# A change to a kernel

A Trainium2 kernel in raw Bass. Each change is traced through the code before it is run; then its result is given, and at the end why.

## The inputs

From the reference program:

~~~python
kernel_name = 'mk_decoder_postln_d2_seqx_r4_00c96a'
~~~

The reference program's inputs, by name, type and shape:

~~~text
x: float32 [16, 256, 256]
ctx_1024: float32 [16, 256, 256]
itok_BxSx64_0_2047: int32 [16, 256, 64]
L0_attn_W_in: float32 [256, 1024]
L0_attn_conv_w: float32 [512, 4]
L0_attn_conv_b: float32 [512]
L0_attn_W_xproj: float32 [512, 96]
L0_attn_W_dt: float32 [64, 512]
L0_attn_b_dt: float32 [512]
L0_attn_A_log: float32 [512, 16]
L0_attn_Dp: float32 [512]
L0_attn_W_out: float32 [512, 256]
L0_xattn_W_q: float32 [256, 256]
L0_xattn_W_kv_down: float32 [128, 256]
L0_xattn_W_kv_up: float32 [512, 128]
L0_xattn_W_out: float32 [256, 256]
L0_ffn_ln1_g: float32 [256]
L0_ffn_ln1_b: float32 [256]
L0_ffn_w1: float32 [1024, 256]
L0_ffn_b1: float32 [1024]
L0_ffn_ln2_g: float32 [1024]
L0_ffn_ln2_b: float32 [1024]
L0_ffn_w2: float32 [256, 1024]
L0_ffn_b2: float32 [256]
L1_attn_head_mask: float32 [16]
L1_attn_qkv_w: float32 [768, 256]
L1_attn_qkv_b: float32 [768]
L1_attn_fc_w: float32 [256, 256]
L1_attn_fc_b: float32 [256]
L1_xattn_Wq: float32 [256, 1024]
L1_xattn_Wkv: float32 [256, 2048]
L1_xattn_Wo: float32 [1024, 256]
L1_xattn_bo: float32 [256]
L1_ffn_router_w: float32 [256, 8]
L1_ffn_w_gate: float32 [8, 256, 128]
L1_ffn_w_up: float32 [8, 256, 128]
L1_ffn_w_down: float32 [8, 128, 256]
L1_ffn_ws_gate: float32 [256, 256]
L1_ffn_ws_up: float32 [256, 256]
L1_ffn_ws_down: float32 [256, 256]
~~~

## The kernel

This version passes the check below. Parts that the changes do not touch are left out, as marked.

~~~python
from contextlib import ExitStack
import numpy as np
import concourse.bass as bass
from concourse import mybir
F32 = mybir.dt.float32
BF16 = mybir.dt.bfloat16
I32 = mybir.dt.int32
ALU = mybir.AluOpType
ACT = mybir.ActivationFunctionType
AX = mybir.AxisListType.X
P = 128
B, T, D = 16, 256, 256
TT = T // P
KD = D // P
DI, NS, TAPS, RANK = 512, 16, 4, 64
# ... lines 16 to 21 left out
VW = H * 17 + 16
# ... lines 23 to 44 left out
def at(i, per, n):
    return i * per + n
def merged(first, second, order):
    ahead, turns = order
    pieces = {"x": first, "y": second}
    next(first), next(second)
    for _ in range(ahead):
        next(first)
# ... lines 53 to 80 left out
RESIDENT = [
# ... lines 82 to 87 left out
    ("wq1", (P, KD, 512), F32), ("wk1", (P, KD, 512), F32), ("wv1", (P, KD, D), F32),
# ... lines 89 to 93 left out
def build(nc, dram, out):
    ctx = ExitStack()
    with ctx:
# ... lines 97 to 100 left out
        W = {name: sb(name, shape, dt) for name, shape, dt in RESIDENT}
        first = 0
        for name, shape in COLUMNS:
            n = int(np.prod(shape))
            W[name] = W["columns"][:, first:first + n]
            if len(shape) > 1:
                W[name] = W[name].rearrange("p (a b) -> p a b", b=shape[1])
            first += n
# ... lines 109 to 128 left out
        VP0, VP1 = sb("VP0", (P, TT, VW)), sb("VP1", (P, TT, VW))
        nm0, nm1 = sb("nm0", (P, TT, P)), sb("nm1", (P, TT, P))
# ... lines 131 to 160 left out
        def in_x(start, shape, dt=F32):
# ... lines 162 to 164 left out
        xc, zs, conv = in_x(EARLY, (M, T)), in_x(EARLY + 1024, (M, T)), in_x(EARLY + 2048, (M, T))
        taps = [in_x(EARLY + 3072 + 512 * k, (2, T)) for k in range(TAPS - 1)]
        yT, csb = in_x(2048, (M, T)), in_x(EARLY + 5120, (2, T))
        bsb = in_x(1536, (2, T))
        dtr = in_x(4096, (T,))
        sp_x, sp_e, sp_l = conv, in_x(EARLY + 3072, (M, T)), in_x(EARLY + 4096, (M, T))
        sp_u = in_x(0, (M, T))
        hbuf = [in_x(3328 + 512 * s, (2, T)) for s in range(HSLOTS)]
        dt_rep = [in_x(7436 + 256 * s, (T,)) for s in range(SLOTS)]
        dtx_rep = [in_x(9484 + 256 * s, (T,)) for s in range(SLOTS)]
        oh_hi, oh_lo = in_x(4352, (P, 32), BF16), in_x(10508, (P, 16), BF16)
        cnt = in_x(6400, (P, 16), BF16)
        ix = [in_x(4608 + 128 * s, (P,)) for s in range(6)]
        ixi = [a.bitcast(I32) for a in ix]
        hib, lob = in_x(11536, (P, 2), BF16), in_x(11664, (P, 2), BF16)
        fh, qb, qT, hn = in_x(0, (TT, FF)), in_x(2048, (TT, FF), BF16), in_x(3072, (KF, T), BF16), in_x(4096, (TT, D))
        fb1, ln2g, ln2b = in_x(7436, (FF,)), in_x(8460, (FF,)), in_x(9484, (FF,))
# ... lines 182 to 189 left out
        ps = ctx.enter_context(nc.psum_tensor("ps", [P, 8, 512], F32))
        def bank(n, a=None):
            ap = ps[:, n, :]
            return ap.rearrange("p (a b) -> p a b", a=a or 2)
# ... lines 194 to 198 left out
        wide_cross, wide_moe, down_cross, down_moe = (
            sem("wide_cross"), sem("wide_moe"), sem("down_cross"), sem("down_moe"))
# ... lines 201 to 212 left out
        pads, decay_ready, dbx, h_ready, hc_ready, y_ps, y_done = (
            sem("pads"), sem("decay_ready"), sem("dbx"), sem("h_ready"), sem("hc_ready"), sem("y_ps"), sem("y_done"))
# ... lines 215 to 227 left out
        gate_ps, up_ps, w_ps, gu_silu, moe_t, moe_h = (
            sem("gate_ps"), sem("up_ps"), sem("w_ps"), sem("gu_silu"), sem("moe_t"), sem("moe_h"))
        batch_done, mask_turned = sem("batch_done"), sem("mask_turned")
        b_sb, dbx_pool = sem("b_sb"), sem("dbx_pool")
        class Attention:
            def __init__(self, tag, base, masked=False, first_pair=0, VP=None, NM=None, place=None, other_keys=0):
                self.base, self.masked, self.first_pair = base, masked, first_pair
                self.VP, self.NM = VP, NM
                if place:
                    self.QT, self.KT = place(0, (4, T)), (place(1024, (4, T)), place(other_keys, (4, T)))
                    self.PT, self.junk = place(2048, (8, TT, T)), place(2048, (8, T))
                    self.OTu = self.QT
                    self.On, self.OT = place(6144, (TT, D)), place(6656, (KD, T))
                    self.ckvT = place(7168, (T,))
                    self.rinv = sb(tag + "_rinv", (P, TT, 4, 4))
                    self.oT_ps, self.norm = sem(tag + "_oT_ps"), sem(tag + "_norm")
                    self.on_ps, self.oT = sem(tag + "_on_ps"), sem(tag + "_oT")
                else:
                    self.kevac, self.rsum = sem(tag + "_kevac"), sem(tag + "_rsum")
                    self.ln, self.shift = sem(tag + "_ln"), sem(tag + "_shift")
                if masked:
                    self.weighed = sem(tag + "_weighed")
                self.proj = sem(tag + "_proj")
                self.evac = sem(tag + "_evac")
                self.vevac = sem(tag + "_vevac")
                self.s_ps = sem(tag + "_s_ps")
                self.rmax = sem(tag + "_rmax")
                self.shift_ps = sem(tag + "_shift_ps")
                self.shifted = sem(tag + "_shifted")
                self.sT_ps = sem(tag + "_sT_ps")
                self.probs = sem(tag + "_probs")
                self.pv = sem(tag + "_pv")
                self.o = sem(tag + "_o")
            def pair_bank(self, u):
# ... lines 262 to 268 stand in the diff
        block = ctx.enter_context(nc.Block())
        @block.sync
        def _(sp):
            def store_rows(i, what, src, half):
                rows = scratch[i % 2, what][:, 512 * half:512 * half + 512]
                return sp.dma_start(rows, src[:, 2 * half:2 * half + 2].rearrange("p m t -> p (m t)"))
            def spread_rows(i, what, k, dst):
                m, e, j = k // 8, k // 4 % 2, k % 4
                first = 32 * j + 16 * e
                rows = scratch[i % 2, what][first:first + 16, T * m:T * m + T]
                return sp.dma_start(dst, rows.unsqueeze(1).to_broadcast([16, 8, T]))
            def load_x(i):
                sp.dma_start(xh[:, i % 2], dram["x"][i].rearrange("a p d -> p a d")).then_inc(x_loaded, 16)
            def load_xT(i):
                sp.dma_start(xTx[:], dram["xT"][i].rearrange("a p d -> p a d")).then_inc(xT_loaded, 16)
            def load_choices(i):
                sp.dma_start(idx[:], dram["idx"][i]).then_inc(idx_loaded, 16)
            def load_ctx(i):
                sp.dma_start(ctxT[:, i % 2], dram["ctxT"][i].rearrange("a p d -> p a d")).then_inc(ctx_loaded[i % 2], 16)
            def load_wide_cross():
                for dst, name in ((wq2, "wq2"), (wk2, "wk2"), (wv2, "wv2")):
                    sp.dma_start(dst, dram[name]).then_inc(wide_cross, 16)
            def load_wide_moe():
                for dst, name in ((wgate, "wgate"), (wup, "wup")):
                    sp.dma_start(dst, dram[name]).then_inc(wide_moe, 16)
            def first_half(i):
# ... lines 295 to 343 left out
                if i + 1 < B:
                    sp.wait_ge(digit_step, at(i, DIGIT_STEPS, DIGIT_STEPS))
                    load_choices(i + 1)
                    sp.wait_ge(att0.proj, at(i, 4, 4))
                    load_xT(i + 1)
            def second_half(i):
                yield
                if i + 2 < B:
                    sp.wait_ge(att2.proj, at(i, 12, 8))
                    load_ctx(i + 2)
                yield
                sp.wait_ge(att2.proj, at(i, 12, 12))
# ... lines 356 to 392 left out
        def _(pe):
# ... lines 394 to 402 left out
            def counted(i, first, last):
                for r in range(first, last):
# ... lines 405 to 454 left out
                              dtr[0:RANK + 2 * NS, :], start=True, stop=True)
                last.then_inc(xdbl, 1)
                yield
                for half in range(2):
                    last = mm(bank(2)[:, half, :], W["rep"][0:RANK + 2 * NS, half, :],
                              dtr[0:RANK + 2 * NS, :], start=True, stop=True)
                last.then_inc(xdbl, 1)
            def mamba(i):
                yield from counts_by_key(i)
                for n in range(UNITS // 4):
                    yield
                    if n == 0:
                        pe.wait_ge(dt_x, at(i, 2, 1))
                        if i:
                            pe.wait_ge(X.sum_read, at(i - 1, 3, 3))
                    if n == 4:
                        pe.wait_ge(y_done, at(i, 2, 1))
                    pe.wait_ge(hc_ready, at(i, UNITS, 4 * n + 4))
                    m, e = n // 2 % 2, n % 2
                    for half in range(2):
                        for j in range(4):
                            last = mm(bank(0)[32 * j:32 * j + 32, m, :], W["sely"][:, e, :],
# ... lines 477 to 485 stand in the diff
            def latent(i):
                yield
                if i == 0:
                    pe.wait_ge(w_rest, 16 * (len(RESIDENT) - FIRST))
                pe.wait_ge(ctx_loaded[i % 2], at(i // 2, 16, 16))
                for k in range(KD):
# ... lines 492 to 498 stand in the diff
                for tt in range(TT):
                    last = mm(bank(3)[:, tt, :], att0.ckvT[:, tt * P:(tt + 1) * P], W["wv0"][:], start=True, stop=True)
# ... lines 501 to 514 stand in the diff
                b0 = a.base
# ... lines 516 to 525 stand in the diff
                        for own in (True, False):
                            for j in range(2):
                                r = slice(64 * j, 64 * j + 64)
                                rows, first = (mask, 0) if own else (mask_other, 64)
                                mm(ps[:, b + j, :], W["identb"][r, first:first + P], rows[r].rearrange("p q k -> p (q k)"),
                                   start=own, stop=False)
                    for qt in range(TT):
                        for j in range(2):
                            r = slice(64 * j, 64 * j + 64)
                            last = mm(ps[:, b + j, qt * T:(qt + 1) * T], a.QT[r, t, qt * P:(qt + 1) * P], a.KT[u % 2][r, t, :],
                                      start=not a.masked, stop=not a.masked or qt == TT - 1)
                    last.then_inc(a.s_ps, 1)
                yield
                pe.wait_ge(a.rmax, at(i, 8, 8))
                for qt in range(TT):
                    last = tr(ps[:, b0, qt * P:(qt + 1) * P], a.NM[:, qt, :], W["ident"][:])
                last.then_inc(a.shift_ps, 1)
                yield
                pe.wait_ge(a.shifted, i + 1)
                ready = a.weighed if a.masked else a.probs
                def scores(n):
                    t, e = n // 4, n % 4 // 2
                    if n >= 2:
                        pe.wait_ge(a.probs, at(i, 16, n - 1))
                    for kt in range(TT):
                        for j in range(2):
                            r = slice(64 * j, 64 * j + 64)
                            last = mm(ps[:, a.sT_bank(n + j), kt * T:(kt + 1) * T], a.KT[e][r, t, kt * P:(kt + 1) * P],
                                      a.QT[r, t, :], start=True, stop=True)
# ... lines 555 to 595 left out
            def ffn(i):
# ... lines 597 to 635 left out
                for tt, b in enumerate((3, 2)):
                    yield
                    if more and tt == 0:
                        pe.wait_ge(cnt_sb, at(i + 1, 4, 2))
                    pe.wait_ge(f_q, at(i, 4, tt + 3))
                    for k in range(KF):
                        last = tr(ps[:, b, :].bitcast(BF16).rearrange("p (k t) -> p k t", t=P)[:, k, :],
                                  qb[:, tt, k * P:(k + 1) * P], W["identb"][:, 0:P])
                    last.then_inc(f_qT_ps, 1)
                for tt in range(TT):
                    yield
                    if more and tt == 0:
                        pe.wait_ge(dt_x, at(i + 1, 2, 1))
                    pe.wait_ge(f_qT, at(i, 3, tt + 2))
                    for k in range(KF):
                        last = mm(bank(0)[:, tt, :], qT[:, k, tt * P:(tt + 1) * P], w2q[:, k, :],
                                  start=(k == 0), stop=(k == KF - 1))
                last.then_inc(X.sum_ps, 1)
                if more:
                    yield from c_and_b(i + 1)
                    yield from counted(i + 1, 2, 4)
                    yield from counts_turned(i + 1)
                else:
                    yield from [None] * 4
            def self_attention(i):
                yield
# ... lines 662 to 668 stand in the diff
                            last = mm(bank(first + t // 2)[:, t % 2, :], w[:, k, t * P:(t + 1) * P], xTy[:, k, :],
                                      start=(k == 0), stop=(k == KD - 1))
                    last.then_inc(att1.proj, 1)
                yield
                pe.wait_ge(att1.vevac, at(i, 2, 1))
                for tt in range(TT):
                    for k in range(KD):
                        last = mm(bank(4)[:, tt, :], xTy[:, k, tt * P:(tt + 1) * P], W["wv1"][:, k, :],
# ... lines 677 to 683 stand in the diff
                yield
                pe.wait_ge(wide_cross, at(i, 48, 48))
                pe.wait_ge(ctx_loaded[i % 2], at(i // 2, 16, 16))
                for n, b in enumerate((5, 6, 7, 5)):
                    yield
                    if n == 3:
                        pe.wait_ge(a.kevac, at(i, 4, 1))
                    for t in (2 * n, 2 * n + 1):
                        for k in range(KD):
                            last = mm(bank(b)[:, t % 2, :], wk2[:, k, t * P:(t + 1) * P], ctxT[:, i % 2, k, :],
                                      start=(k == 0), stop=(k == KD - 1))
                    last.then_inc(a.proj, 1)
                for n, b in enumerate((6, 7, 5, 6)):
                    yield
                    if n < 3:
                        pe.wait_ge(a.kevac, at(i, 4, n + 2))
                    else:
                        pe.wait_ge(a.vevac, at(i, 4, 1))
                    for k in range(KD):
                        last = mm(ps[:, b, :], ctxT[:, i % 2, k, n // 2 * P:(n // 2 + 1) * P],
                                  wv2[:, k, n % 2 * 512:(n % 2 + 1) * 512], start=(k == 0), stop=(k == KD - 1))
                    last.then_inc(a.proj, 1)
# ... lines 706 to 726 stand in the diff
                        for g in range(2):
                            r = slice(64 * g, 64 * g + 64)
                            last = mm(ps[:, a.pair_bank(u) + g, qt * T:(qt + 1) * T], QT2[r, u, qt * P:(qt + 1) * P],
                                      KT2[r, u, :], start=True, stop=True)
                    last.then_inc(a.s_ps, 1)
                yield
                pe.wait_ge(a.shift, i + 1)
                turned_shift = ps[:, 4, 0:P].bitcast(BF16)
                for qt in range(TT):
                    last = tr(turned_shift[:, qt * P:(qt + 1) * P], shiftb[:, qt, :], W["identb"][:, 0:P])
                last.then_inc(a.shift_ps, 1)
                yield
                pe.wait_ge(a.shifted, i + 1)
                def scores(n):
                    t = n // 2
                    both = [(slice(64 * g, 64 * g + 64), a.sT_bank(n + g)) for g in range(2)]
                    if n >= 2:
                        pe.wait_ge(a.probs, at(i, 16, n - 1))
                    for r, b in both:
                        mm(bank(b), W["selx"][r, t, :], shiftT[r, :].unsqueeze(1).to_broadcast([64, TT, T]),
                           start=True, stop=False)
                    for kt in range(TT):
                        for r, b in both:
                            last = mm(ps[:, b, kt * T:(kt + 1) * T], KT2[r, t, kt * P:(kt + 1) * P], QT2[r, t, :],
                                      start=False, stop=kt == TT - 1)
                            if kt == TT - 1:
                                last.then_inc(a.sT_ps, 1)
                def times_v(t):
                    pe.wait_ge(a.probs, at(i, 16, 2 * t + 2))
                    if t >= 2 and t % 2 == 0:
                        pe.wait_ge(a.o, at(i, 4, t // 2))
                    for kt in range(TT):
                        for g in range(2):
                            n, h = 2 * t + g, 8 * g + t
                            last = mm(ps[64 * g:64 * g + 64, 4, t % 2 * T:(t % 2 + 1) * T],
                                      VV[:, kt, 64 * h:64 * h + 64], PT64[:, n % WSLOTS, kt, :],
                                      start=(kt == 0), stop=(kt == TT - 1))
                    last.then_inc(a.pv, 1)
                for n in range(0, 16, 2):
                    yield
                    scores(n)
                    if n >= 4:
                        yield
                        times_v(n // 2 - 2)
                yield
                times_v(6)
# ... lines 773 to 783 stand in the diff
            def moe(i):
                yield
                x_transposed(Y, Y.x_ready, at(i, 2, 2), at(i, 3, 3), 7, xh[:, i % 2])
                for tt in range(TT):
                    for k in range(KD):
                        last = mm(ps[:, 6, tt * E:(tt + 1) * E], xTy[:, k, tt * P:(tt + 1) * P], W["router"][:, k, :],
                                  start=(k == 0), stop=(k == KD - 1))
                last.then_inc(r_ps, 1)
                def tiles(c):
                    return (8, 9) if c == 0 else (2 * c - 2, 2 * c - 1)
                def gate_or_up(c, b, w):
                    for j, f in enumerate(tiles(c)):
                        for k in range(KD):
                            last = mm(bank(b)[:, j, :], w[:, k, f * P:(f + 1) * P], xTy[:, k, :],
                                      start=(k == 0), stop=(k == KD - 1))
                    return last
                def weights(c, b):
                    for j, e in enumerate(tiles(c)):
                        last = mm(bank(b)[:, j, :], W["selx"][:, e, :], wT[:], start=True, stop=True)
                    return last
                yield
                pe.wait_ge(wide_moe, at(i, 32, 32))
                gate_or_up(0, 4, wgate).then_inc(gate_ps, 1)
# ... lines 807 to 823 left out
                yield
                pe.wait_ge(gu_silu, at(i, 5, 2))
                gate_or_up(2, 6, wgate).then_inc(gate_ps, 1)
                yield
                pe.wait_ge(moe_t, at(i, 5, 2))
                gate_or_up(2, 7, wup).then_inc(up_ps, 1)
                weights(2, 4).then_inc(w_ps, 1)
                yield
                pe.wait_ge(moe_h, at(i, 4, 1))
                gate_or_up(3, 5, wgate).then_inc(gate_ps, 1)
                yield
                pe.wait_ge(gu_silu, at(i, 5, 3))
                gate_or_up(3, 6, wup).then_inc(up_ps, 1)
                yield
                pe.wait_ge(moe_t, at(i, 5, 3))
                weights(3, 7).then_inc(w_ps, 1)
                pe.wait_ge(moe_h, at(i, 4, 2))
                gate_or_up(4, 4, wgate).then_inc(gate_ps, 1)
                yield
                pe.wait_ge(gu_silu, at(i, 5, 4))
                gate_or_up(4, 5, wup).then_inc(up_ps, 1)
                yield
                pe.wait_ge(moe_t, at(i, 5, 4))
# ... lines 847 to 858 stand in the diff
            def all_first():
                pe.wait_ge(w_front, 16 * FRONT)
                pe.wait_ge(xT_loaded, 16)
                pe.wait_ge(setup_v, 5)
                for n in range(3):
                    projected(0, n)
                for _ in counted(0, 0, 4):
                    pass
                pe.wait_ge(cnt_sb, 4)
                projected(0, 3)
                pe.wait_ge(quant_v, 2)
                pe.wait_ge(w_first, 16 * (FIRST - FRONT))
                mm(ps[:, 4, 0:2], W["ones"][:], wscale[:, 0:2], start=True, stop=True).then_inc(setup_t, 1)
                for piece in (low_rank, c_and_b, counts_turned):
                    for _ in piece(0):
                        pass
                for i in range(B):
                    yield from mamba(i)
                    yield from latent(i)
                    yield from ffn(i)
            def all_second():
                for i in range(B):
                    yield from self_attention(i)
# ... lines 882 to 885 left out
        def _(act):
# ... lines 887 to 896 left out
            def rstd_guess_of(S, i, c, n):
# ... lines 898 to 900 left out
                f(S.rstd[:], S.lnv[:], ACT.Exp, scale=-0.5).then_inc(S.rstd_guess, 1)
            def xT_copy(S, dst, b, nth):
                act.wait_ge(S.xT_ps, nth)
                f(dst[:], bank(b), ACT.Copy).then_inc(S.xT_ready, 1)
            def count_copy(i, r):
                act.wait_ge(cnt_ps, at(i, 4, r + 1))
                f(cnt[0:32, 32 * r:32 * r + 32, :], ps[0:32, 3, :].rearrange("p (q l) -> p q l", l=16),
                  ACT.Copy).then_inc(cnt_sb, 1)
            def conv_products(i, half):
# ... lines 910 to 912 left out
                for j in range(2):
                    m = 2 * half + j
                    f(conv[:, m, :], bank(half)[:, j, :], ACT.Identity, bias=W["convb"][:, m:m + 1],
                      scale=W["convw"][:, m, TAPS - 1:TAPS])
                    for k in range(TAPS - 1):
                        late = TAPS - 1 - k
                        last = f(taps[k][:, j, late:T], bank(half)[:, j, 0:T - late], ACT.Copy,
                                 scale=W["convw"][:, m, k:k + 1])
# ... lines 921 to 929 left out
            def dt_rank(i):
                act.wait_ge(xdbl, at(i, 3, 1))
                f(dtr[0:RANK + 2 * NS, :], ps[0:RANK + 2 * NS, 0, 0:T], ACT.Copy).then_inc(dtr_sb, 1)
            def c_copy(i):
                act.wait_ge(xdbl, at(i, 3, 2))
                f(csb, bank(1), ACT.Copy).then_inc(c_sb, 1)
                act.wait_ge(xdbl, at(i, 3, 3))
                f(bsb, bank(2), ACT.Copy).then_inc(b_sb, 1)
            def softplus_parts(i, half):
# ... lines 939 to 947 left out
                f(sp_e[:, ms], sp_e[:, ms], ACT.Exp, scale=-1.0).then_inc(dt_exp, 1)
                act.wait_ge(dt_exp, at(i, 2, half + 1))
                f(sp_l[:, ms], sp_e[:, ms], ACT.Ln, bias=onec[:, 0:1]).then_inc(dt_ln, 1)
            def mamba(i, c, before):
# ... lines 952 to 954 left out
                    before.close()
                for k in range(UNITS):
                    yield
                    table(EXP_LN)
                    act.wait_ge(rep_dt[k % SLOTS], at(i, 64, 16 * (k // SLOTS + 1)))
                    if k < 2:
                        act.wait_ge(pads, at(i, 2, k + 1))
                    if k >= 2:
                        act.wait_ge(h_ready, at(i, UNITS, k - 1))
                    for half in range(2):
                        last = f(ps[:, 1 + 2 * (k % 2), half * T + 1:(half + 1) * T], dt_rep[k % SLOTS][:, 1:T], ACT.Exp,
                                 scale=aneg[:, k, half:half + 1])
                    last.then_inc(decay_ready, 1)
            def latent(i, c):
                yield
                act.wait_ge(att0.proj, at(i, 4, 1))
                f(att0.ckvT, ps[:, 3, 0:T], ACT.Copy).then_inc(att0.evac, 1)
                yield
                rstd_guess_of(X, i, c, 1)
                yield
                act.wait_ge(att0.proj, at(i, 4, 2))
                for t, b in enumerate((0, 0, 2, 2)):
# ... lines 977 to 983 stand in the diff
                yield
# ... lines 985 to 991 stand in the diff
                b0 = a.base
                def output(t):
                    act.wait_ge(a.pv, at(i, 4, t + 1))
                    f(a.OTu[:, t, :], bank(b0)[:, t % 2, :], ACT.Copy).then_inc(a.o, 1)
                for n in range(16):
                    yield
                    table(EXP_LN)
                    act.wait_ge(a.sT_ps, at(i, 16, n + 1))
                    if n >= 8 and n % 4 == 0:
                        act.wait_ge(a.pv, at(i, 4, n // 4 - 1))
                    f(a.PT[:, n % 8].rearrange("p k q -> p (k q)"), ps[:, a.sT_bank(n), :], ACT.Exp).then_inc(a.probs, 1)
                    if n >= 9 and n % 4 == 1:
                        output(n // 4 - 2)
                yield
                output(2)
                yield
                output(3)
                yield
                act.wait_ge(a.on_ps, i + 1)
                f(a.OT, bank(b0 + 3), ACT.Copy).then_inc(a.oT, 1)
            def ffn(i, c):
                more = i + 1 < B
# ... lines 1014 to 1025 left out
                f(qT[:, 0:KD, :], ps[:, 3, :].bitcast(BF16).rearrange("p (k t) -> p k t", t=T)[:, 0:KD, :],
                  ACT.Copy).then_inc(f_qT, 1)
# ... lines 1028 to 1041 left out
                yield
                if more:
                    dt_rank(i + 1)
                for half in range(2):
                    yield
                    if more:
                        softplus_parts(i + 1, half)
                    yield
                    if more:
                        count_copy(i + 1, half)
                for tt, b in enumerate((3, 2)):
                    yield
                    act.wait_ge(f_qT_ps, at(i, 3, tt + 2))
                    f(qT[:, :, tt * P:(tt + 1) * P], ps[:, b, :].bitcast(BF16).rearrange("p (k t) -> p k t", t=P),
                      ACT.Copy).then_inc(f_qT, 1)
                yield
                if more:
                    c_copy(i + 1)
                for r in (2, 3):
                    yield
                    if more:
                        count_copy(i + 1, r)
            def self_attention(i, c):
# ... lines 1065 to 1076 stand in the diff
                for n, b in enumerate((5, 6, 7, 5)):
                    yield
                    act.wait_ge(a.proj, at(i, 12, n + 1))
                    f(KT2[:, 2 * n:2 * n + 2, :], bank(b), ACT.Copy).then_inc(a.kevac, 1)
                    if n == 0:
                        yield
                        rstd_guess_of(Y, i, c, 1)
                for n, b in enumerate((6, 7, 5, 6)):
                    yield
                    act.wait_ge(a.proj, at(i, 12, n + 5))
# ... lines 1087 to 1093 stand in the diff
                def output(j):
                    act.wait_ge(a.pv, at(i, 8, 2 * j + 2))
                    f(OT2[:, 2 * j:2 * j + 2, :], bank(4), ACT.Copy).then_inc(a.o, 1)
                for u in range(8):
                    yield
                    table(EXP_LN)
                    act.wait_ge(a.rmax, at(i, 8, u + 1))
                    if u >= 2:
                        act.wait_ge(a.rsum, at(i, 8, u - 1))
                    for qt in range(TT):
                        for g in range(2):
                            last = f(junk2[:, 4 * (u % 2) + 2 * qt + g], ps[:, a.pair_bank(u) + g, qt * T:(qt + 1) * T], ACT.Exp,
                                     bias=rmax[:, qt, g, u:u + 1], accum_out=rsum[:, qt, g, u:u + 1])
                    last.then_inc(a.rsum, 1)
                yield
                table(EXP_LN)
                act.wait_ge(a.rsum, at(i, 8, 8))
                f(rsum[:], rsum[:], ACT.Ln).then_inc(a.ln, 1)
                yield
                act.wait_ge(a.shift_ps, i + 1)
                f(shiftT[:], ps[:, 4, 0:P].bitcast(BF16), ACT.Copy).then_inc(a.shifted, 1)
                for n in range(16):
                    yield
# ... lines 1117 to 1129 left out
            def moe(i, c):
# ... lines 1131 to 1138 left out
                for n, b in enumerate((4, 6, 6, 5, 4)):
# ... lines 1140 to 1145 left out
                    if n == 1:
                        yield
                        act.wait_ge(wT_ps, i + 1)
                        f(wT[:], ps[:, 4, 0:P].bitcast(BF16), ACT.Copy).then_inc(wT_sb, 1)
# ... lines 1150 to 1212 left out
        def _(v):
# ... lines 1214 to 1218 left out
            def constants():
# ... lines 1220 to 1229 left out
                for buf, value in ((VP0, 1.0), (VP1, 1.0), (nm0, 0.0), (nm1, 0.0), (shiftb, 0.0), (wsplit, 0.0)):
# ... lines 1231 to 1352 left out
            def mamba(i, c, before, dt_steps):
# ... lines 1354 to 1367 left out
                def gate(pair):
# ... lines 1369 to 1374 left out
                    tt_(yT[:, 2 * pair:2 * pair + 2, :], zs[:, 2 * pair:2 * pair + 2, :], y, ALU.mult).then_inc(y_done, 1)
# ... lines 1376 to 1394 left out
                        yield
                    if k % 4 == 3:
                        v.wait_ge(dbx_pool, at(i, UNITS // 4, k // 4 + 1))
                    else:
                        v.wait_ge(dbx, at(i, 24, k // 4 * 3 + k % 4 + 1))
                    v.wait_ge(decay_ready, at(i, UNITS, k + 1))
                    nc.vector.tensor_tensor_scan(flat(hbuf[k % HSLOTS]), ps[:, 1 + 2 * (k % 2), :], flat(hbuf[k % HSLOTS]),
                                                 0.0, ALU.mult, ALU.add).then_inc(h_ready, 1)
                    if k == 18:
                        gate(0)
                yield
                gate(1)
                for k in range(TAPS - 1):
                    nc.vector.memset(taps[k][:, :, 0:TAPS - 1 - k], 0.0)
                v.wait_ge(x_loaded, at(i, 16, 16))
                yield from residual_norm(X, i, c, 1, 1, bank(1), X.x_ready)
            def latent(i, c):
                yield from narrow_attention(i, c, att0, None)
                yield from residual_norm(X, i, c, 2, 2, bank(0), X.x_ready)
            def narrow_attention(i, c, a, copy_values):
                b0 = a.base
                at_nm = a.NM.rearrange("p q (g r) -> p g q r", r=32)
                for u in range(8):
                    t, b = u // 2, a.pair_bank(u)
                    yield
                    v.wait_ge(a.s_ps, at(i, 8, u + 1))
                    last = nc.vector.tensor_reduce(at_nm[:, u % 2::2, :, 16 + t],
                                                   ps[:, b:b + 2, :].rearrange("p g (q k) -> p g q k", k=T),
                                                   AX, ALU.max, negate=True)
                    last.then_inc(a.rmax, 1)
                    if u == 0 and copy_values:
                        copy_values()
                yield
                v.wait_ge(a.shift_ps, i + 1)
                tt_(a.QT, a.QT, ps[:, b0, 0:T].unsqueeze(1).to_broadcast([P, 4, T]), ALU.add).then_inc(a.shifted, 1)
                if a.masked:
                    for n in range(16):
                        yield
                        v.wait_ge(a.probs, at(i, 16, n + 1))
                        stt(a.PT[:, n % 8], a.PT[:, n % 8], 4.0, cntk[:], ALU.min, ALU.mult).then_inc(a.weighed, 1)
                yield
                for qt in range(TT):
                    v.wait_ge(a.oT_ps, at(i, 2, qt + 1))
                    o = ps[:, b0 + 1 + qt, :].rearrange("p (t g r) -> p t g r", g=4, r=32)
                    c.link(nc.vector.reciprocal(a.rinv[:, qt], o[:, :, :, 16]))
                    tt_(a.On[:, qt, :].rearrange("p (g t d) -> p t g d", g=4, t=4), o[:, :, :, 0:16],
                        a.rinv[:, qt].unsqueeze(3).to_broadcast([P, 4, 4, 16]), ALU.mult).then_inc(a.norm, 1)
            def ffn(i, c, next_steps):
                x = xh[:, i % 2]
                yield
                v.wait_ge(X.x_ready, at(i, 3, 2))
                yield from normalised(X, i, c, 3, x, hn, D, W["ln1g"][:], W["ln1b"][:])
                for tt in range(TT):
                    c.did(scaled(X, x, hn, tt, W["ln1g"][:], W["ln1b"][:]))
                c.settle()
                yield from quantised(i, c, hn, D, 2)
                yield
# ... lines 1452 to 1473 left out
                    yield from dt_half(next_steps, i + 1, 0)
                else:
                    yield from [None] * 2
                for r in (2, 3):
                    yield
                    if i + 1 < B:
                        one_hots(r)
                yield
                c.link(tt_(x, x, W["fb2"][:].unsqueeze(1).to_broadcast([P, TT, D]), ALU.add))
            def ffn_end(i):
                x = xh[:, i % 2]
                c = Chain(v, end_step, i, END_STEPS)
                v.wait_ge(X.sum_ps, at(i, 3, 3))
                for tt in range(TT):
                    last = stt(x[:, tt, :], bank(0)[:, tt, :], small[:, 4, tt:tt + 1], x[:, tt, :], ALU.mult, ALU.add)
                last.then_inc(X.sum_read, 1)
                v.wait_ge(X.sum_read, at(i, 3, 3))
                yield from normalised(X, i, c, 5, x, x, D)
                for tt in range(TT):
                    last = scaled(X, x, x, tt)
                last.then_inc(X.x_ready, 1)
                c.close()
# ... lines 1496 to 1502 stand in the diff
                last.then_inc(att1.vevac, 1)
                def self_values():
                    v.wait_ge(att1.proj, at(i, 3, 3))
                    for t in range(TT):
                        last = tt_(heads(VP1)[:, t], bank(4)[:, t, :].rearrange("p (h d) -> p h d", d=16),
                                   W["vb1"][:].rearrange("p (h d) -> p h d", d=16), ALU.add)
                    last.then_inc(att1.vevac, 1)
                yield from narrow_attention(i, c, att1, self_values)
                c.link(tt_(x, x, W["ob1"][:].unsqueeze(1).to_broadcast([P, TT, D]), ALU.add))
                yield from residual_norm(Y, i, c, 1, 1, bank(4), Y.x_ready)
            def cross_attention(i, c):
                a = att2
                x = xh[:, i % 2]
                for u in range(8):
                    yield
                    v.wait_ge(a.s_ps, at(i, 8, u + 1))
                    b = a.pair_bank(u)
                    nc.vector.tensor_reduce(rmax[:, :, :, u].rearrange("p q g -> p g q"),
                                            ps[:, b:b + 2, :].rearrange("p g (q k) -> p g q k", k=T),
                                            AX, ALU.max, negate=True).then_inc(a.rmax, 1)
                part = lambda n: shiftb[:].rearrange("p q (g r) -> p q g r", r=64)[:, :, :, 8 * n:8 * n + 8]
                yield
# ... lines 1525 to 1533 left out
            def moe(i, c):
# ... lines 1535 to 1565 left out
                for n in range(5):
# ... lines 1567 to 1577 left out
                    tt_(mhT[:, f0:f0 + 2, :], t1[:, n % 2], bank(ws[n]), ALU.mult).then_inc(moe_h, 1)
# ... lines 1579 to 1616 left out
def layouts(a):
# ... lines 1618 to 1670 left out
    return {
# ... lines 1672 to 1687 left out
        "wq1": tiles(heads16(qkv[:, 0].reshape(D, D).T)), "wk1": tiles(heads16(qkv[:, 1].reshape(D, D).T)),
# ... lines 1689 to 1711 left out
~~~

## The check

Each version is built for the chip and then run in the instruction-level simulator with its race detector on. The run must end, and the outputs must be finite and agree with the reference within bounds. A version can fail by a data race, a semaphore race, a deadlock, NaN or inf, wrong values, a read of memory that it has not written, or a refusal by the build. The simulator fills memory that was never written with NaN and refuses most reads of bytes that still belong to an earlier tile.

## Change 1, to the kernel above

~~~diff
--- before.py
+++ after.py
@@ -262,7 +262,7 @@
                 return self.base + 2 * ((u + self.first_pair) % 2)
             def sT_bank(self, n):
                 return self.base + 1 + n % 3
-        att0 = Attention("lat", 0, True, 0, VP0, nm0, in_x, 10508)
+        att0 = Attention("lat", 0, True, 1, VP0, nm0, in_x, 10508)
         att1 = Attention("self", 4, False, 1, VP1, nm1, in_y, 7424)
         att2 = Attention("cross", 4)
         heads = lambda vp: vp[:, :, 0:17 * H].rearrange("p t (h d) -> p t h d", d=17)[:, :, :, 0:16]
@@ -477,9 +477,10 @@
                                       hbuf[(4 * n + j) % HSLOTS][:, half, :], start=(e + half == 0), stop=(e + half == 2))
                     last.then_inc(y_ps, 1)
                 yield
-                pe.wait_ge(y_done, at(i, 2, 2))
                 for tt in range(TT):
                     for m in range(M):
+                        if tt == 0 and m == 2:
+                            pe.wait_ge(y_done, at(i, 2, 2))
                         last = mm(bank(1)[:, tt, :], yT[:, m, tt * P:(tt + 1) * P], W["wout"][:, m, :],
                                   start=(m == 0), stop=(m == M - 1))
                 last.then_inc(X.sum_ps, 1)
@@ -492,7 +493,7 @@
                     last = mm(ps[:, 3, 0:T], W["wdown0"][:, k, :], ctxT[:, i % 2, k, :], start=(k == 0), stop=(k == KD - 1))
                 last.then_inc(att0.proj, 1)
                 yield
-                pe.wait_ge(att0.evac, at(i, 3, 1))
+                pe.wait_ge(att0.evac, at(i, 5, 1))
                 for t, b in enumerate((0, 0, 2, 2)):
                     last = mm(bank(b)[:, t % 2, :], W["wk0"][:, t * P:(t + 1) * P], att0.ckvT, start=True, stop=True)
                 last.then_inc(att0.proj, 1)
@@ -501,14 +502,15 @@
                 last.then_inc(att0.proj, 1)
                 yield
                 x_transposed(X, X.x_ready, at(i, 3, 1), i + 1, 1, xh[:, i % 2])
-                pe.wait_ge(att0.evac, at(i, 3, 2))
                 for t, b in enumerate((1, 1, 0, 0)):
+                    if t == 2:
+                        pe.wait_ge(att0.evac, at(i, 5, 2))
                     for k in range(KD):
                         last = mm(bank(b)[:, t % 2, :], W["wq0"][:, k, t * P:(t + 1) * P], xTx[:, k, :],
                                   start=(k == 0), stop=(k == KD - 1))
                 last.then_inc(att0.proj, 1)
                 yield
-                pe.wait_ge(att0.evac, at(i, 3, 3))
+                pe.wait_ge(att0.evac, at(i, 5, 4))
                 pe.wait_ge(att0.vevac, at(i, 1, 1))
                 yield from narrow_attention(i, att0, W["wo0"], X)
             def narrow_attention(i, a, wo, S):
@@ -516,10 +518,14 @@
                 for u in range(8):
                     yield
                     t, b = u // 2, a.pair_bank(u)
+                    if u == 0 and not a.masked:
+                        pe.wait_ge(a.evac, at(i, 2, 2))
                     if u == 1 and not a.masked:
                         pe.wait_ge(a.vevac, at(i, 2, 2))
                     if u >= 2:
                         pe.wait_ge(a.rmax, at(i, 8, u - 1))
+                    if u == 1 and a.masked:
+                        pe.wait_ge(a.evac, at(i, 5, 5))
                     if a.masked:
                         pe.wait_ge(cnt_max, i + 1)
                         pe.wait_ge(mask_turned, at(i, 32, 32))
@@ -662,7 +668,7 @@
                 if i:
                     pe.wait_ge(Y.sum_read, at(i - 1, 3, 3))
                 x_transposed(Y, X.x_ready, at(i, 3, 3), at(i, 3, 1), 7, xh[:, i % 2])
-                for n, (first, w) in enumerate(((4, W["wq1"]), (6, W["wk1"]))):
+                for n, (first, w) in enumerate(((6, W["wk1"]), (4, W["wq1"]))):
                     yield
                     for t in range(4):
                         for k in range(KD):
@@ -677,7 +683,7 @@
                                   start=(k == 0), stop=(k == KD - 1))
                 last.then_inc(att1.proj, 1)
                 yield
-                pe.wait_ge(att1.evac, i + 1)
+                pe.wait_ge(att1.evac, at(i, 2, 1))
                 yield from narrow_attention(i, att1, W["wo1"], Y)
             def cross_attention(i):
                 a = att2
@@ -706,21 +712,21 @@
                 yield
                 pe.wait_ge(a.vevac, at(i, 4, 2))
                 x_transposed(Y, Y.x_ready, at(i, 2, 1), at(i, 3, 2), 7, xh[:, i % 2])
-                for n, b in enumerate((4, 5, 6, 4)):
+                for n, b in enumerate((4, 5, 6, 7)):
                     yield
                     if n == 1 or n == 2:
                         pe.wait_ge(a.vevac, at(i, 4, n + 2))
-                    if n == 3:
-                        pe.wait_ge(a.evac, at(i, 4, 1))
                     for t in (2 * n, 2 * n + 1):
                         for k in range(KD):
                             last = mm(bank(b)[:, t % 2, :], wq2[:, k, t * P:(t + 1) * P], xTy[:, k, :],
                                       start=(k == 0), stop=(k == KD - 1))
                     last.then_inc(a.proj, 1)
                 yield
-                pe.wait_ge(a.evac, at(i, 4, 4))
+                pe.wait_ge(a.evac, at(i, 4, 2))
                 for u in range(8):
                     yield
+                    if u == 1:
+                        pe.wait_ge(a.evac, at(i, 4, 4))
                     if u >= 2:
                         pe.wait_ge(a.rsum, at(i, 8, u - 1))
                     for qt in range(TT):
@@ -773,11 +779,13 @@
                 times_v(7)
                 yield
                 pe.wait_ge(down_cross, at(i, 16, 16))
-                pe.wait_ge(a.o, at(i, 4, 4))
+                pe.wait_ge(a.o, at(i, 4, 3))
                 for tt in range(TT):
                     if tt:
                         yield
                     for k in range(8):
+                        if tt == 0 and k == 6:
+                            pe.wait_ge(a.o, at(i, 4, 4))
                         last = mm(bank(5)[:, tt, :], OT2[:, k, tt * P:(tt + 1) * P], wo2[:, k, :],
                                   start=(k == 0), stop=(k == 7))
                 last.then_inc(Y.sum_ps, 1)
@@ -847,12 +855,13 @@
                 weights(4, 6).then_inc(w_ps, 1)
                 yield
                 pe.wait_ge(down_moe, at(i, 16, 16))
-                pe.wait_ge(moe_h, at(i, 4, 4))
                 order = (8, 9, 0, 1, 2, 3, 4, 5, 6, 7)
                 for tt in range(TT):
                     if tt:
                         yield
                     for n, f in enumerate(order):
+                        if tt == 0 and n in (2, 8):
+                            pe.wait_ge(moe_h, at(i, 4, 3 if n == 2 else 4))
                         last = mm(bank(7)[:, tt, :], mhT[:, f, tt * P:(tt + 1) * P], wmoe[:, f, :],
                                   start=(n == 0), stop=(n == KM - 1))
                 last.then_inc(Y.sum_ps, 1)
@@ -977,7 +986,8 @@
                     for e in range(2):
                         last = f(att0.KT[e][:, t, :], bank(b)[:, t % 2, :], ACT.Identity, bias=augp[:, e, t:t + 1],
                                  scale=W["pick"][:, e:e + 1])
-                last.then_inc(att0.evac, 1)
+                    if t % 2:
+                        last.then_inc(att0.evac, 1)
                 yield
                 act.wait_ge(att0.proj, at(i, 4, 3))
                 f(heads(VP0), bank(3).rearrange("p t (h d) -> p t h d", d=16), ACT.Copy).then_inc(att0.vevac, 1)
@@ -985,7 +995,7 @@
                 xT_copy(X, xTx, 1, i + 1)
                 yield
                 act.wait_ge(att0.proj, at(i, 4, 4))
-                f(att0.QT[:, 0:2, :], bank(1), ACT.Copy, scale=0.25)
+                f(att0.QT[:, 0:2, :], bank(1), ACT.Copy, scale=0.25).then_inc(att0.evac, 1)
                 f(att0.QT[:, 2:4, :], bank(0), ACT.Copy, scale=0.25).then_inc(att0.evac, 1)
                 yield from narrow_attention(i, att0)
             def narrow_attention(i, a):
@@ -1065,12 +1075,13 @@
                 yield
                 xT_copy(Y, xTy, 7, at(i, 3, 1))
                 yield
-                act.wait_ge(att1.proj, at(i, 3, 2))
+                act.wait_ge(att1.proj, at(i, 3, 1))
                 for t in range(4):
                     for e in range(2):
                         last = f(att1.KT[e][:, t, :], bank(6 + t // 2)[:, t % 2, :], ACT.Identity,
                                  bias=kbp[:, e, t:t + 1], scale=hmp[:, e, t:t + 1])
-                last.then_inc(att1.evac, 1)
+                    if t % 2:
+                        last.then_inc(att1.evac, 1)
                 yield from narrow_attention(i, att1)
             def cross_attention(i, c):
                 a = att2
@@ -1087,7 +1098,7 @@
                     f(VV[:, n // 2, n % 2 * 512:(n % 2 + 1) * 512], ps[:, b, :], ACT.Copy).then_inc(a.vevac, 1)
                 yield
                 xT_copy(Y, xTy, 7, at(i, 3, 2))
-                for n, b in enumerate((4, 5, 6, 4)):
+                for n, b in enumerate((4, 5, 6, 7)):
                     yield
                     act.wait_ge(a.proj, at(i, 12, n + 9))
                     f(QT2[:, 2 * n:2 * n + 2, :], bank(b), ACT.Copy, scale=0.125).then_inc(a.evac, 1)
@@ -1496,7 +1507,7 @@
             def self_attention(i, c):
                 x = xh[:, i % 2]
                 yield
-                v.wait_ge(att1.proj, at(i, 3, 1))
+                v.wait_ge(att1.proj, at(i, 3, 2))
                 for t in range(4):
                     last = ts(att1.QT[:, t, :], bank(4 + t // 2)[:, t % 2, :], hmq[:, t:t + 1], qbh[:, t:t + 1],
                               ALU.mult, ALU.add)
~~~

### Trace

1. Hunks in order.
- att0 first_pair 0→1: score pairs for u=0 move to banks 2,3 and for u=1 to banks 0,1.
- mamba: the wait on y_done=2 moves to tt=0, m=2; it touches yT and bank 1.
- latent: att0.evac goes from 3 to 5 per batch; the Q projection waits at t=2; scores wait for 4.
- narrow_attention: new waits at u=0 (unmasked, evac 2) and u=1 (masked, evac 5).
- self_attention: K is projected before Q (banks 6,7, then 4,5); att1.evac is 2 per batch.
- cross: Q banks become 4,5,6,7; evac 2 is awaited before u=0 and evac 4 at u=1; the output projection waits on a.o 3, then 4 at k=6.
- moe down projection: the wait on moe_h 4 ahead of the loop becomes moe_h 3 at n=2 and moe_h 4 at n=8; it touches mhT and bank 7.
- ScalarE: increments after K halves and Q halves; att1 waits proj 1; cross Q reads bank 7 last. VectorE: the att1 Q copy waits proj 2.

2. att0.evac values for i=0: ckvT gives 1, KT t=0,1 gives 2, KT t=2,3 gives 3, QT[0:2] gives 4, QT[2:4] gives 5. For i=1 they are 6 to 10, and at(1,5,1)=6 agrees. All of them come from ScalarE, a strict FIFO queue in the Trainium skill, so the counts come up in order. Does Q t=2 overwrite bank 0 too soon? K t=0,1 leave bank 0 at evac 2, and `if t == 2: pe.wait_ge(att0.evac, at(i, 5, 2))` covers it. Q t=0,1 go into bank 1 after x_transposed. Its body is left out, so its own wait on xT_ready cannot be quoted, but that call is unchanged.

3. att0 scores, u=0: pair_bank = 0+2*((0+1)%2) = 2, so banks 2,3. Bank 2 held K t=2,3 (evac 3) and bank 3 held V (vevac 1). Both are awaited, evac even to 4, which also supplies QT[:,0]. u=1 uses banks 0,1: bank 1 was read at evac 4, bank 0 at evac 5, and `pe.wait_ge(a.evac, at(i, 5, 5))` stands before its matmuls. A middle trip, u=4, needs QT t=2 and follows evac 5. u=7 uses banks 0,1; the shift transpose into bank 0 waits for rmax 8. Closed.

4. mamba output. dbx counts 24 = 3 per group of four, so UNITS is 32 and n runs 0..7. At n=4 the PE waits for y_done 1, so yT m=0,1 are ready when m=0 starts; m=2 waits for y_done 2. Does the early first matmul hit bank 1 while decays live there? Even k use bank 1, last k=30. The n=7 trip waits for hc_ready 32. The hc producer is left out, but a product made from hbuf of k=31 follows that scan, and the k=30 scan precedes it on VectorE. Nothing printed points to a conflict.

5. self_attention. proj 1 is now K; ScalarE waits for proj 1 and reads banks 6,7. VectorE waits for proj 2 and reads Q from banks 4,5. V into bank 4 waits for vevac 1. u=0 writes banks 6,7 after evac 2 by `if u == 0 and not a.masked`; u=1 writes 4,5 after vevac 2, which is the V copy from bank 4. Consumers and producers match, and no cycle appears: K does not need Q's evacuation. Closed.

6. cross Q. Bank 7 for n=3 was last the transpose bank; wq2 matmuls on xTy have to follow its copy. Bank 5 waits for vevac 3, bank 6 for vevac 4. u=0 writes 4,5 after evac 2 (the reads of 4 and 5); u=1 writes 6,7 after evac 4. QT2[:,1] is covered by evac 1. Closed.

7. cross output. OT2 tiles 0..5 are `a.o` 1..3; tiles 6,7 are `a.o` 4, awaited at k=6. Bank 5 was last read by the exp of n=15 (4+1+15%3 = 5), and times_v(7) waits for probs 16. Closed by that wait.

8. moe: who fills bank 7 before the down projection? The tail runs:
- `pe.wait_ge(moe_t, at(i, 5, 3))` then `weights(3, 7).then_inc(w_ps, 1)`
- `pe.wait_ge(moe_h, at(i, 4, 2))` then gate 4 into bank 4
- gu_silu 4, then up 4 into bank 5
- moe_t 4, then `weights(4, 6)`
- wait on down_moe, then the loop into `bank(7)`.

So bank 7 last holds the routing weights of c=3. Their reader on VectorE is `tt_(mhT[:, f0:f0+2, :], t1[:, n % 2], bank(ws[n]), ALU.mult).then_inc(moe_h, 1)` at n=3.

9. Which moe_h count is that read? moe_h has 4 per batch although n runs 5 times; c=0 holds tiles 8,9, which have no row among the weight calls printed. So moe_h 1..4 belong to c=1..4. Check by bank reuse: gate 4 into bank 4 waits for moe_h 2, and bank 4 held weights(2,4); consistent. So bank 7 is released by moe_h 3. The moe_t counts, 5 per batch, are c+1: weights(3,7) waits for moe_t 3, the release of up 2 from bank 7. moe_t 4 is therefore the c=3 product of gate and up, which frees bank 6 and makes the t1 that the bank 7 multiply consumes.

10. Is the read of bank 7 finished when the down projection starts? For i=0, tt=0: n=0 (f=8) and n=1 (f=9) write `bank(7)[:, 0, :]` having waited only for moe_h 2 and moe_t 4. The multiply that reads bank 7 needs t1 of c=3, so it comes after moe_t 4 on VectorE. The first wait on moe_h 3 is at n=2, after two groups member writes, the first with start=True. The operands are sound (tiles 8,9 come before, tiles 0..5 by moe_h 3, tiles 6,7 by moe_h 4), but the destination bank is not. The old wait for moe_h 4 ahead of the loop protected it.

11. Could something else order it? down_moe is a DMA load of weights and says nothing about this VectorE read. The yield lets the other stream's instructions in, and one of those could wait on a later VectorE increment; no printed line does so as a guard, and it would have to happen in all 16 batches. weights(4,6) only delays the PE by two matmuls, which is timing and not order. The Trainium skill gives a TensorE write with a VectorE read on one bank and quadrant at once as a PSUM_COLLISION, with wrong data for the reader. Lines 1567 to 1577 are left out, but the printed multiply and the semaphore arithmetic fix the reader.

12. The other moved waits hold on the printed lines. The moe down projection overwrites bank 7 before moe_h 3 is awaited, an unordered write against a VectorE read. No hang follows, since every awaited count is still reached. The forecast is a data race on PSUM bank 7, reported in the first batch's moe; wrong values would be only its consequence.

Verdict before the run: it fails with a data race (chance of passing: 8 in 100).

### Result

The version failed with a data race.

~~~text
PsumBankConflict: PSUM bank conflict (core 0): PE WRITE(ps) and the earlier DVE READ(ps) both use PSUM bank 7, partitions 0-31, and nothing orders them: the earlier instruction is DVE instruction #540 and engine PE is only synchronized with DVE instructions through #538.
Prior Instruction I-29675 : DVE TensorTensor wait:S[moe_t]>=4 out=[dt.float32@region_y_set+1024:[[9216, 128], [1, 512]]] in=[dt.float32@region_y_set+4096:[[9216, 128], [1, 512]], dt.float32@ps_set+3584:[[4096, 128], [1, 512]]] op=AluOpType.mult  update:S[moe_h]++1
Current Instruction I-4318 :  PE Matmult wait:S[down_moe]>=16 out=[dt.float32@ps_set+3584:[[4096, 128], [1, 256]]] in=[dt.float32@down_set+2048:[[2560, 128], [1, 256]], dt.float32@region_y_set+2048:[[9216, 128], [1, 128]]] start_tensor_calc=True stop_tensor_calc=False tile_size=(128, 128) tile_position=(0, 0) 
~~~

## Trying a fix

Step 10 found this: the PE Matmult into `bank(7)` carries `down_moe` 16, while DVE #540, released by `moe_t` 4, still reads bank 7 and increments `moe_h`; PE knows DVE only through #538. `moe_h` 3 must be awaited before n=0; 4 can stay at n=8.

~~~diff
--- before.py
+++ after.py
@@ -856,4 +856,5 @@
                 yield
                 pe.wait_ge(down_moe, at(i, 16, 16))
+                pe.wait_ge(moe_h, at(i, 4, 3))
                 order = (8, 9, 0, 1, 2, 3, 4, 5, 6, 7)
                 for tt in range(TT):
@@ -861,6 +862,6 @@
                         yield
                     for n, f in enumerate(order):
-                        if tt == 0 and n in (2, 8):
-                            pe.wait_ge(moe_h, at(i, 4, 3 if n == 2 else 4))
+                        if tt == 0 and n == 8:
+                            pe.wait_ge(moe_h, at(i, 4, 4))
                         last = mm(bank(7)[:, tt, :], mhT[:, f, tt * P:(tt + 1) * P], wmoe[:, f, :],
                                   start=(n == 0), stop=(n == KM - 1))
~~~

The third `moe_h` increment comes from the multiply that reads bank 7, so the first down matmul now follows that read. It also covers tiles 0 to 5, and the wait for 4 still precedes tiles 6 and 7. The third increment needs only work already issued, so no cycle arises. The remaining risk is a second fault in the other moved waits, likely only where they rest on left-out lines, such as the bank 1 handover in mamba. Chance of passing: 88 in 100.

The patched version passed the check.

The pass confirms that waiting for `moe_h` 3 before n=0 removes the reported conflict, and no second fault showed behind it; the patched version was not run on a chip. The patch cures the fault. It gives up the start of the n=0 and n=1 matmuls ahead of `moe_h` 3, while the later wait for 4 at n=8, and with it this part of the change, remains. The two hunks were tested together.

## Why change 1 failed

The rule is the PSUM page of the Trainium skill: a TensorE write while VectorE reads the same bank and quadrant raises `PSUM_COLLISION`, with mostly wrong data for the reader. The order has to cover the destination bank as well as the operands. Before the change, `pe.wait_ge(moe_h, at(i, 4, 4))` ahead of the loop covered both. A chip would be harmed whenever the accesses overlap; not run.

The trace in hindsight. The forecast was right, and steps 8 to 10 decided it. The message's offsets confirm step 9's inference, made with the multiply's loop body left out: output at `region_y_set+1024` is tile 4, the first of c=3, since f=8 is read at `+2048`.

A phrase in step 10 is false: "having waited only for moe_h 2 and moe_t 4". PE had also waited for gu_silu 4 and down_moe 16, as step 8 lists. Neither orders the multiply.

Step 11's doubt about another ordering is settled by "only synchronized with DVE instructions through #538". Step 4 leaned on the left-out hc producer, and step 2 on the left-out x_transposed, so step 12 says too much with "hold on the printed lines"; the patched version passed with both moved waits in place.

To carry over. When a wait ahead of an accumulation loop is split to follow its operands, also find the last reader of the destination PSUM bank on another engine, and see that its count, or another wait that orders the read, still stands before the first matmul.
